# A change to a kernel

A Trainium2 kernel in raw Bass. Each change is traced through the code before it is run; then its result is given, and at the end why.

## The inputs

From the reference program:

~~~python
kernel_name = 'mk_seq_preln_d1_jaxref_r8_32d78f'
~~~

The reference program's inputs, by name, type and shape:

~~~text
L0_attn_inputs: float32 [8, 512, 128]
L0_attn_ln1_g: float32 [128]
L0_attn_ln1_b: float32 [128]
L0_attn_Wq: float32 [128, 16, 8]
L0_attn_Wk: float32 [128, 16, 8]
L0_attn_Wv: float32 [128, 16, 8]
L0_attn_Whq: float32 [16, 8, 32]
L0_attn_Whk: float32 [16, 8, 32]
L0_attn_Wo: float32 [16, 8, 128]
L0_attn_ln2_g: float32 [128]
L0_attn_ln2_b: float32 [128]
L0_attn_W1: float32 [128, 512]
L0_attn_b1: float32 [512]
L0_attn_W2: float32 [512, 128]
L0_attn_b2: float32 [128]
L0_ffn_wqkv: float32 [2, 128, 1536]
L0_ffn_q_scale: float32 [2, 64]
L0_ffn_k_scale: float32 [2, 64]
L0_ffn_wo: float32 [2, 512, 128]
L0_ffn_ln_g: float32 [2, 128]
L0_ffn_ln_b: float32 [2, 128]
L0_ffn_w1: float32 [2, 128, 682]
L0_ffn_b1: float32 [2, 682]
L0_ffn_w2: float32 [2, 341, 128]
L0_ffn_b2: float32 [2, 128]
~~~

## The kernel

This version passes the check below. Parts that the changes do not touch are left out, as marked.

~~~python
from contextlib import ExitStack
import numpy as np
import concourse.bass as bass
from concourse import mybir
ALU = mybir.AluOpType
ACT = mybir.ActivationFunctionType
AX = mybir.AxisListType
F32 = mybir.dt.float32
F16 = mybir.dt.float16
BF16 = mybir.dt.bfloat16
P = 128
B, S, D = 8, 512, 128
DEPTH = 2
TPB = S // P
NT = B * TPB
H, DH, NB = 16, 8, 32
MLP = 512
SHIFT = 64.0
# ... lines 19 to 25 stand in the diff
LAST_SLOT = B * SLOTS + 6
LOOP_FROM = 24
LOOP_TURNS = 3
LOOP_TO = LOOP_FROM + LOOP_TURNS * PAIR
TILE_SLOTS = 5
def streams(n):
    s = {}
    x = n + LEAD_SCORES
    s["scores"] = x if 0 <= x < B * SLOTS else None
    x = n + LEAD_MAX
    s["max"] = x if 0 <= x < B * SLOTS else None
    s["exp"] = n if 0 <= n < B * SLOTS else None
    s["pv"] = n // 2 - 1 if n % 2 == 0 and 2 <= n <= B * SLOTS else None
    s["out"] = n // UNITS - 1 if n % UNITS == 0 and UNITS <= n <= B * SLOTS else None
    prep, k = (n + LEAD_PREP) // SLOTS, (n + LEAD_PREP) % SLOTS
    s["prep"] = [] if not 0 <= prep < B else [
        (prep * TPB + t, k - TILE_SLOTS * t) for t in range(TPB) if 0 <= k - TILE_SLOTS * t <= 11]
    return s
def bench_uses(n):
    s = streams(n)
    uses = []
    for step, at in (("stack_q0", 8), ("stack_q1", 9), ("stack_k0", 10), ("stack_k1", 11),
                     ("xn", 0), ("qkv", 1), ("clq", 2), ("clk", 3)):
        uses += [(step, tile) for tile, k in s["prep"] if k == at]
    x = n - UNITS - 1
    if x % UNITS == 0 and 0 <= x // UNITS < B * 4:
        uses.append(("heads_out", x // UNITS))
    x = n - SLOTS - 3
    if x % SLOTS == 0 and 0 <= x // SLOTS < B:
        uses.append(("att_t", x // SLOTS))
    x = n - SLOTS - 5
    if x % SLOTS == 0 and 0 <= x // SLOTS < B:
        uses.append(("proj", x // SLOTS))
    x = n + 5
    if x % UNITS == 0 and 0 <= x // UNITS < B * 4:
# ... lines 61 to 71 stand in the diff
        slot(n, 0)
    with eng.Fori(0, LOOP_TURNS) as turn:
        for n in range(LOOP_FROM, LOOP_FROM + PAIR):
            slot(n, turn)
# ... lines 76 to 83 stand in the diff
            eng.wait_ge(sem, count)
    else:
        assert count > 0
        eng.wait_ge(sem, turn * per_pair + count)
def tile_at(turn, tile):
    return tile if isinstance(turn, int) else turn * (2 * TPB) + tile
def build(nc, a, debug=None):
    with ExitStack() as ctx:
        a["semaphores"] = ctx
        def sb(name, shape, dt=F32, c=ctx):
            return c.enter_context(nc.sbuf_tensor(name, shape, dt))
        X = sb("X", [P, NT, D])
        Z = sb("Z", [P, NT, D])
# ... lines 97 to 150 left out
        for side in range(2):
# ... lines 152 to 174 left out
def normalise_input(nc, a, X, Z, R1):
    x_tiles = a["x"].rearrange("b (t p) d -> p b t d", p=P)
    with ExitStack() as ctx:
        def sb(name, shape, dt=F32):
            return ctx.enter_context(nc.sbuf_tensor(name, shape, dt))
        def sem(name):
            return a["semaphores"].enter_context(nc.semaphore(name))
# ... lines 182 to 202 left out
        def _(dve):
            nc.vector.memset(eps[:, 0:1], 1e-5)
            nc.vector.memset(eps[:, 1:2], 1e-6).then_inc(eps_set, 1)
            for b in range(B):
                dve.wait_ge(loaded[b], 16)
                for t in range(b * TPB, (b + 1) * TPB):
                    nc.vector.bn_stats(stats[:, t, :], X[:, t, :]).then_inc(stats_done, 1)
# ... lines 210 to 216 left out
            nc.vector.reciprocal(r0[:], dev[:]).then_inc(r0_done, 1)
            dve.wait_ge(r0_done, 1)
            nc.vector.tensor_tensor(var1[:], r0[:], r0[:], ALU.mult).then_inc(r0_sq_done, 1)
            dve.wait_ge(r0_sq_done, 1)
            nc.vector.tensor_tensor(var1[:], var1[:], moments[:, :, 1], ALU.mult).then_inc(var1_done, 1)
# ... lines 222 to 229 left out
        def _(act):
            act.wait_ge(eps_set, 1)
            act.wait_ge(moments_done, 1)
            nc.scalar.activation(dev[:], moments[:, :, 1], ACT.Sqrt, bias=eps[:, 0:1]).then_inc(dev_done, 1)
            act.wait_ge(var1_done, 1)
            nc.scalar.activation(dev1[:], var1[:], ACT.Sqrt, bias=eps[:, 1:2]).then_inc(dev_done, 1)
def clustered_attention(nc, a, Z, R1):
    with ExitStack() as ctx:
        def sb(name, shape, dt=F32):
            return ctx.enter_context(nc.sbuf_tensor(name, shape, dt))
        def ps(name, shape, dt=F32):
            return ctx.enter_context(nc.psum_tensor(name, shape, dt))
        def sem(name):
            return a["semaphores"].enter_context(nc.semaphore(name))
        ident = sb("ident", [P, P])
        ident16 = sb("ident16", [P, P], F16)
        w_qkv = sb("w_qkv", [P, 3, D])
        w_qT = sb("w_qT", [P, 2, D])
        w_hash = sb("w_hash", [P, 2, H * NB])
        w_cl = sb("w_cl", [P, 2, H * NB])
        w_o = sb("w_o", [P, D])
        ln1 = sb("ln1", [P, 2])
        xn = sb("xn", [P, 2, D])
        xnT = sb("xnT", [P, 2, P])
        qkv = sb("qkv", [P, 2, 3, D])
        cl = sb("cl", [P, 2, 2, H * NB])
        cl_max = sb("cl_max", [P, 2, 2, H])
        cl_sum = sb("cl_sum", [P, 2, 2, H])
        cl_inv = sb("cl_inv", [P, 2, 2, H])
        stack_tok = sb("stack_tok", [P, 2, H, P], F16)
        stack = sb("stack", [P, 2, 2, H, S], F16)
        v_pad = sb("v_pad", [P, 2, TPB, H, 32])
        row_max = sb("row_max", [P, 2, TPB, 4])
        shift_tok = sb("shift_tok", [P, TPB, 2, 4], F16)
        shift_row = sb("shift_row", [8, S], F16)
        prob = sb("prob", [P, 4, 4, S])
        heads_raw = sb("heads_raw", [P, S])
# ... lines 267 to 277 stand in the diff
            block = setup.enter_context(nc.Block())
            loads = [(ident[:], a["ident"]), (ident16[:], a["ident16"]),
                     (w_qkv[:, 0, :], a["wq"]), (w_qkv[:, 1, :], a["wk"]), (w_qkv[:, 2, :], a["wv"]),
                     (w_qT[:, 0, :], a["wqT"]), (w_qT[:, 1, :], a["wkT"]),
                     (w_hash[:, 0, :], a["whq"]), (w_hash[:, 1, :], a["whk"]),
                     (w_o[:], a["wo"]), (ln1[:, 0:1], a["ln1_g"]), (ln1[:, 1:2], a["ln1_b"])]
            @block.sync
            def _(sp):
                for dst, src in loads:
                    sp.dma_start(dst, src).then_inc(w_loaded, 16)
            @block.tensor
            def _(pe):
                pe.wait_ge(w_loaded, 16 * len(loads))
# ... lines 291 to 294 left out
            def _(dve):
                nc.vector.memset(stack_tok[:], 0.0).then_inc(folded, 1)
                nc.vector.memset(v_pad[:], 0.0).then_inc(folded, 1)
# ... lines 298 to 304 left out
        bench_filled = sem("bench_filled")
        proj_added = sem("proj_added")
        xn_made = sem("xn_made")
        xnT_made = sem("xnT_made")
        qkv_made = sem("qkv_made")
        cl_max_made = sem("cl_max_made")
        cl_sub_made = sem("cl_sub_made")
        cl_exp_made = sem("cl_exp_made")
        cl_sum_made = sem("cl_sum_made")
        cl_inv_made = sem("cl_inv_made")
        cl_scaled = sem("cl_scaled")
        cl_share_made = sem("cl_share_made")
        hi_made = sem("hi_made")
        lo_made = sem("lo_made")
        v_made = sem("v_made")
        stack_made = sem("stack_made")
        max_scored = sem("max_scored")
        max_made = sem("max_made")
        shift_hi_made = sem("shift_hi_made")
        shift_made = sem("shift_made")
        shift_row_made = sem("shift_row_made")
        shift_placed = sem("shift_placed")
        scored = sem("scored")
        exp_made = sem("exp_made")
        pv_made = sem("pv_made")
        heads_moved = sem("heads_moved")
        inv_made = sem("inv_made")
        att_made = sem("att_made")
        att_T_made = sem("att_T_made")
        block = ctx.enter_context(nc.Block())
        def filled(eng, n, turn, use):
            wait(eng, bench_filled, BENCH_ORDER[(n, use)] + 1, turn, BENCH_PER_PAIR)
        @block.tensor
        def _(pe):
            def bench_is_free(n, turn, use):
                if before(n, use) is None:
                    return
                step, x = before(n, use)
                if step == "xn":
                    wait(pe, xnT_made, x + 1, turn, 2 * TPB)
                elif step == "qkv":
                    wait(pe, qkv_made, x + 1, turn, 2 * TPB)
                elif step in ("clq", "clk"):
                    wait(pe, cl_sub_made, 2 * x + (step == "clk") + 1, turn, 4 * TPB)
                elif step[:5] == "stack":
                    wait(pe, stack_made, 4 * x + STACKS.index(step) + 1, turn, 8 * TPB)
                elif step == "heads_out":
                    wait(pe, att_made, x + 1, turn, 8)
                elif step == "att_t":
                    wait(pe, att_T_made, x + 1, turn, 2)
                elif step == "proj":
# ... lines 356 to 445 stand in the diff
                    if k == 0:
                        wait(dve, xnT_made, tile - 1, turn, 2 * TPB)
                        T = tile_at(turn, tile)
# ... lines 449 to 515 stand in the diff
                        c = 2 * tile + side
                        if k == 4 + side:
                            wait(dve, cl_exp_made, c + 1, turn, 4 * TPB)
                            nc.vector.tensor_reduce(cl_sum[:, par, side, :],
                                                    cl[:, par, side].rearrange("p (h n) -> p h n", n=NB),
                                                    AX.X, ALU.add).then_inc(cl_sum_made, 1)
# ... lines 522 to 531 stand in the diff
                            wait(dve, stack_made, 4 * (tile - 1) + 2 * side + 2, turn, 8 * TPB)
                            share = cl[:, par, side].rearrange("p (h n) -> p h n", n=NB)
                            for dst in ((0, 2 * NB) if side == 0 else (0, NB)):
                                nc.vector.tensor_copy(stack_tok[:, side, :, dst:dst + NB], share)
                            feat = qkv[:, par, side].rearrange("p (h f) -> p h f", f=DH)
                            for dst in ((96, 112) if side == 0 else (96, 104)):
                                ins = nc.vector.tensor_copy(stack_tok[:, side, :, dst:dst + DH], feat)
                            ins.then_inc(hi_made, 1)
# ... lines 540 to 574 stand in the diff
                            wait(act, cl_sub_made, 2 * tile + side + 1, turn, 4 * TPB)
                            e = cl[:, tile % 2, side]
                            nc.scalar.activation(e, e, ACT.Exp).then_inc(cl_exp_made, 1)
                    if k == 9:
                        wait(act, qkv_made, tile + 1, turn, 2 * TPB)
                        wait(act, pv_made, 16 * (tile // TPB - 1), turn, PAIR // 2)
                        nc.scalar.activation(v_pad[:, tile // TPB % 2, tile % TPB, :, 0:DH],
                                             qkv[:, tile % 2, 2].rearrange("p (h f) -> p h f", f=DH),
                                             ACT.Copy).then_inc(v_made, 1)
            over_slots(act, slot)
        @block.gpsimd
        def _(pool):
            def slot(n, turn):
                for tile, k in streams(n)["prep"]:
                    par = tile % 2
                    for side in range(2):
                        c = 2 * tile + side
# ... lines 592 to 598 stand in the diff
                        if k == 6 + side:
                            wait(pool, hi_made, c + 1, turn, 4 * TPB)
                            lo = NB if side == 0 else 2 * NB
                            nc.gpsimd.tensor_tensor(stack_tok[:, side, :, lo:lo + NB], share,
                                                    stack_tok[:, side, :, 0:NB], ALU.subtract)
                            lo = 104 if side == 0 else 112
                            nc.gpsimd.tensor_tensor(stack_tok[:, side, :, lo:lo + DH], feat,
                                                    stack_tok[:, side, :, 96:96 + DH],
                                                    ALU.subtract).then_inc(lo_made, 1)
            over_slots(pool, slot)
        @block.sync
        def _(sp):
            def slot(n, turn):
                for step, g in bench_uses(n):
                    if step == "shift":
                        wait(sp, shift_row_made, g + 1, turn, 8)
                        heads = slice(4 * (g % 4), 4 * (g % 4) + 4)
                        for part in range(2):
                            sp.dma_start(stack[120 + part:121 + part, g // 4 % 2, 0, heads, :],
                                         shift_row[4 * part:4 * part + 4, :]).then_inc(shift_placed, 16)
# ... lines 619 to 637 left out
def token_moments(nc, a, src, mean, inv_dev, eps, tag):
    with ExitStack() as ctx:
        def sb(name, shape, dt=F32):
            return ctx.enter_context(nc.sbuf_tensor(tag + name, shape, dt))
        def sem(name):
            return a["semaphores"].enter_context(nc.semaphore(tag + name))
# ... lines 644 to 668 left out
def attention_mlp(nc, a, X, Z, mean, inv_dev):
    MC = MLP // P
    with ExitStack() as ctx:
        def sb(name, shape, dt=F32):
            return ctx.enter_context(nc.sbuf_tensor("mlp_" + name, shape, dt))
        def ps(name, shape, dt=F32):
            return ctx.enter_context(nc.psum_tensor("mlp_" + name, shape, dt))
        def sem(name):
            return a["semaphores"].enter_context(nc.semaphore("mlp_" + name))
        ident = sb("ident", [P, P])
# ... lines 679 to 706 left out
        def tiles(buf, b, turn):
            first = b * TPB if isinstance(turn, int) else turn * (2 * TPB) + b * TPB
# ... lines 709 to 745 left out
            def slot(n, turn):
                b = n - 1
                if 0 <= b < B:
                    wait(pool, added, b - 1, turn, 2)
                    nc.gpsimd.tensor_tensor(base[:, b % 2], tiles(X, b, turn), tiles(Z, b, turn),
                                            ALU.add).then_inc(base_half, 1)
                    wait(pool, base_half, b + 1, turn, 2)
                    nc.gpsimd.tensor_tensor(base[:, b % 2], base[:, b % 2],
                                            b2_rows[:].unsqueeze(1).to_broadcast([P, TPB, D]),
                                            ALU.add).then_inc(base_made, 1)
            run(pool, slot)
        @block.scalar
        def _(act):
            act.wait_ge(loaded, all_loaded)
            def slot(n, turn):
                b = n
                if b < B:
                    wait(act, turned, b + 1, turn, 2)
                    wait(act, h_filled, MC * (b - 1), turn, 2 * MC)
                    nc.scalar.activation(yT[:, b % 2, :], t_ps[:], ACT.Identity, bias=ln2[:, 1:2],
                                         scale=ln2[:, 0:1]).then_inc(yT_made, 1)
                b = n - 1
                if 0 <= b < B:
                    for c in (0, 2):
                        wait(act, h_filled, MC * b + c + 1, turn, 2 * MC)
                        wait(act, o_filled, b - 1, turn, 2)
                        nc.scalar.activation(hid[:, b % 2, c, :], h_ps[:, c, :], ACT.Relu,
                                             bias=b1[:, c:c + 1]).then_inc(h_act, 1)
            run(act, slot)
        @block.tensor
        def _(pe):
            pe.wait_ge(loaded, all_loaded)
            def slot(n, turn):
                b = n
                if b < B:
                    wait(pe, y_made, b + 1, turn, 2)
                    wait(pe, yT_made, b, turn, 2)
                    for t in range(TPB):
                        mm = nc.tensor.transpose(t_ps[:, t * P:(t + 1) * P], y[:, b % 2, t, :], ident[:])
# ... lines 785 to 793 left out
                if 0 <= b < B:
# ... lines 795 to 797 left out
                    for t in range(TPB):
                        for c in range(MC):
                            mm = nc.tensor.matmul(o_ps[:, t * D:(t + 1) * D],
# ... lines 801 to 804 left out
def turn_tokens(nc, a, X, mean, inv_dev, XT):
    with ExitStack() as ctx:
        def sem(name):
            return a["semaphores"].enter_context(nc.semaphore("turn_" + name))
        ident = ctx.enter_context(nc.sbuf_tensor("turn_ident", [P, P], F32))
# ... lines 810 to 820 left out
            def slot(n, turn):
                wait(dve, turned, n - 1, turn, 2)
                for t in range(TPB):
                    T = n * TPB + t if isinstance(turn, int) else turn * (2 * TPB) + n * TPB + t
                    ins = nc.vector.tensor_scalar(w[:, n % 2, t, :], flat(X[:, bass.ds(T, 1), :]),
                                                  mean[:, bass.ds(T, 1)], inv_dev[:, bass.ds(T, 1)],
                                                  ALU.subtract, ALU.mult)
                ins.then_inc(made, 1)
            run(dve, slot)
        @block.tensor
        def _(pe):
            pe.wait_ge(loaded, 16)
            def slot(n, turn):
                wait(pe, made, n + 1, turn, 2)
                wait(pe, moved, n - 1, turn, 2)
                for t in range(TPB):
                    mm = nc.tensor.transpose(t_ps[:, n % 2, t * P:(t + 1) * P], w[:, n % 2, t, :], ident[:])
                mm.then_inc(turned, 1)
# ... lines 839 to 841 left out
            def slot(n, turn):
                wait(act, turned, n + 1, turn, 2)
                b = n if isinstance(turn, int) else turn * 2 + n
                nc.scalar.activation(flat(XT[:, bass.ds(b, 1), :]), t_ps[:, n % 2, :], ACT.Copy).then_inc(moved, 1)
# ... lines 846 to 851 left out
def local_attention(nc, a, layer, XT, C, VAR):
    tag = f"la{layer}_"
    with ExitStack() as ctx:
        def sb(name, shape, dt=F32):
            return ctx.enter_context(nc.sbuf_tensor(tag + name, shape, dt))
        def ps(name, shape, dt=F32):
            return ctx.enter_context(nc.psum_tensor(tag + name, shape, dt))
        def sem(name):
            return a["layer_semaphores"](tag + name)
        ident = sb("ident", [P, P])
# ... lines 862 to 885 left out
        prob = sb("prob", [P, 2, 4, 2 * P])
# ... lines 887 to 905 left out
        v_made = sem("v_made")
# ... lines 907 to 914 left out
        nt1, nt2, nt3, inv_made = sem("newton1"), sem("newton2"), sem("newton3"), sem("inv_made")
        q_gain_made = sem("q_gain_made")
        s_filled = sem("s_filled")
        max_made = sem("max_made")
        bias_made = sem("bias_made")
        exp_made = sem("exp_made")
# ... lines 921 to 985 left out
            def transpose(T, use, turn):
                r = ring_index(T, use)
                ring_free(r, turn)
                if use == 3:
                    wait(pe, added_rot, 2 * T + 1, turn, 16)
                else:
                    wait(pe, k_scaled, T + 1, turn, 8)
                for c in range(4):
                    mm = nc.tensor.transpose(ring_ps[:, r % 2, c * P:(c + 1) * P],
                                             turned[:, T % 2, use - 3, c * P:(c + 1) * P], ident[:])
                mm.then_inc(ring_filled, 1)
# ... lines 997 to 1286 left out
            def slot(n, turn):
                T = n - 1
                if 0 <= T < NT:
                    for side in range(2):
                        wait(pool, rot_read, 2 * T + side + 1, turn, 16)
                        r = ring_index(T - 2, 3 + side)
                        if T >= 2:
                            wait(pool, ring_filled, r + 1 - missing(r), turn, RING)
                        nc.gpsimd.tensor_tensor(turned[:, T % 2, side], plain[:, side], swapped[:, side],
                                                ALU.add).then_inc(added_rot, 1)
                    wait(pool, inv_made, T + 1, turn, 8)
                    wait(pool, added_rot, 2 * T + 2, turn, 16)
                    k = turned[:, T % 2, 1].rearrange("p (h f) -> p h f", f=LD)
                    nc.gpsimd.tensor_tensor(k, k, inv[:, T % 2, LH:2 * LH].unsqueeze(2).to_broadcast([P, LH, LD]),
                                            ALU.mult).then_inc(k_scaled, 1)
# ... lines 1302 to 1310 left out
        def ps(name, shape, dt=F32):
            return ctx.enter_context(nc.psum_tensor(tag + name, shape, dt))
# ... lines 1313 to 1327 left out
        dev_made, inv_made, div_made, hn_made = sem("dev"), sem("inv"), sem("div"), sem("hn")
# ... lines 1329 to 1384 left out
            def slot(n, turn):
                b = n
                if b < B:
                    for i, (_, m) in enumerate(HC):
                        wait(act, g_filled, NC * b + i + 1, turn, 2 * NC)
                        wait(act, prod_made, NC * (b - 1), turn, 2 * NC)
                        nc.scalar.activation(gate[0:m, b % 2, i, :], g_ps[0:m, i, :], ACT.Gelu,
                                             bias=b1[0:m, 1, i:i + 1]).then_inc(gate_made, 1)
# ... lines 1393 to 1420 left out
        ident = ctx.enter_context(nc.sbuf_tensor("end_ident", [P, P], F32))
# ... lines 1422 to 1436 left out
            def slot(n, turn):
                wait(act, turned, n - 1, turn, 2)
                b = n if isinstance(turn, int) else turn * 2 + n
                nc.scalar.activation(xt[:, n % 2, :], flat(XT[:, bass.ds(b, 1), :]), ACT.Copy).then_inc(copied, 1)
# ... lines 1441 to 1444 left out
            def slot(n, turn):
                wait(pe, copied, n + 1, turn, 2)
                wait(pe, added, n - 1, turn, 2)
                for t in range(TPB):
                    mm = nc.tensor.transpose(t_ps[:, n % 2, t * P:(t + 1) * P],
                                             xt[:, n % 2, t * P:(t + 1) * P], ident[:])
                mm.then_inc(turned, 1)
# ... lines 1452 to 1454 left out
            def slot(n, turn):
                wait(dve, turned, n + 1, turn, 2)
                first = n * TPB if isinstance(turn, int) else turn * (2 * TPB) + n * TPB
                x = X[:, bass.ds(first, TPB), :]
                nc.vector.tensor_tensor(x, t_ps[:, n % 2, :].rearrange("p (t d) -> p t d", d=D), x,
                                        ALU.add).then_inc(added, 1)
            run(dve, slot)
def rotary_tables():
    half = np.arange(0, LD, 2, dtype=np.float32)
# ... lines 1464 to 1468 left out
    scale = (base[None, :] ** power[:, None]).astype(np.float32)
# ... lines 1470 to 1489 left out
~~~

## The check

Each version is built for the chip and then run in the instruction-level simulator with its race detector on. The run must end, and the outputs must be finite and agree with the reference within bounds. A version can fail by a data race, a semaphore race, a deadlock, NaN or inf, wrong values, a read of memory that it has not written, or a refusal by the build. The simulator fills memory that was never written with NaN and refuses most reads of bytes that still belong to an earlier tile.

## Change 1, to the kernel above

~~~diff
--- before.py
+++ after.py
@@ -19,7 +19,7 @@
 UNITS = 8
 SLOTS = 4 * UNITS
 PAIR = 2 * SLOTS
-LEAD_SCORES = 2
+LEAD_SCORES = 1
 LEAD_MAX = 13
 LEAD_PREP = 40
 FIRST_SLOT = -LEAD_PREP
@@ -61,11 +61,13 @@
         uses.append(("shift", x // UNITS))
     return uses
 STACKS = ("stack_q0", "stack_q1", "stack_k0", "stack_k1")
+VECTOR_EMPTIES = ("clq", "clk", "heads_out", "proj", "shift")
 BENCH_ORDER = {}
 for _n in range(FIRST_SLOT, LAST_SLOT):
     for _u in bench_uses(_n):
         BENCH_ORDER[(_n, _u)] = len(BENCH_ORDER)
 BENCH_LIST = list(BENCH_ORDER)
+BENCH_BANKS = 3
 BENCH_PER_PAIR = sum(len(bench_uses(n)) for n in range(LOOP_FROM, LOOP_FROM + PAIR))
 def over_slots(eng, slot):
     for n in range(FIRST_SLOT, LOOP_FROM):
@@ -76,8 +78,10 @@
     for n in range(LOOP_TO, LAST_SLOT):
         slot(n, 0)
 def before(n, use):
-    order = BENCH_ORDER[(n, use)]
-    return BENCH_LIST[order - 1][1] if order else None
+    order = BENCH_ORDER[(n, use)] - BENCH_BANKS
+    return BENCH_LIST[order][1] if order >= 0 else None
+def bank_of(n, use):
+    return BENCH_ORDER[(n, use)] % BENCH_BANKS
 def wait(eng, sem, count, turn=0, per_pair=0):
     if isinstance(turn, int):
         if count > 0:
@@ -267,11 +271,10 @@
         inv_sum = sb("inv_sum", [P, TPB, 4])
         att_tok = sb("att_tok", [P, TPB, H, DH])
         att_T = sb("att_T", [P, S])
-        scores_ps = ps("scores_ps", [P, 2, 2, S])
+        scores_ps = ps("scores_ps", [P, 2, S])
         max_ps = ps("max_ps", [P, 2, S])
         heads_ps = ps("heads_ps", [P, S])
-        bench = ps("bench", [P, S])
-        bench16 = bench[:].bitcast(F16)
+        bench_ps = ps("bench", [P, BENCH_BANKS, S])
         with ExitStack() as setup:
             w_loaded = a["semaphores"].enter_context(nc.semaphore("w_loaded"))
             folded = a["semaphores"].enter_context(nc.semaphore("folded"))
@@ -356,90 +359,130 @@
                     wait(pe, proj_added, x + 1, turn, 2)
                 elif step == "shift":
                     wait(pe, shift_row_made, x + 1, turn, 8)
-            def slot(n, turn):
-                s = streams(n)
-                if s["scores"] is not None:
-                    u = s["scores"]
-                    par, g, kt, pr = u // SLOTS % 2, u // UNITS % 4, u % UNITS // 2, u % 2
-                    if u % UNITS == 0:
-                        wait(pe, shift_placed, 32 * (u // UNITS + 1), turn, 32 * 8)
-                    wait(pe, exp_made, u - 1, turn, PAIR)
-                    for i in range(2):
-                        h = 4 * g + 2 * pr + i
-                        mm = nc.tensor.matmul(scores_ps[:, u % 2, i, :],
-                                              stack[:, par, 1, h, kt * P:(kt + 1) * P],
-                                              stack[:, par, 0, h, :], start=True, stop=True)
-                    mm.then_inc(scored, 1)
-                if s["max"] is not None:
-                    u = s["max"]
-                    par, g, w = u // SLOTS % 2, u // UNITS % 4, u % UNITS
-                    h = 4 * g + w // 2
-                    if u % SLOTS == 0:
-                        wait(pe, stack_made, 16 * (u // SLOTS + 1), turn, 16 * 2)
-                    for i in range(2):
-                        qt = 2 * (w % 2) + i
-                        wait(pe, max_made, 2 * u + i - 1, turn, 2 * PAIR)
-                        nc.tensor.matmul(max_ps[:, i, :], stack[:, par, 0, h, qt * P:(qt + 1) * P],
-                                         stack[:, par, 1, h, :], start=True, stop=True).then_inc(max_scored, 1)
+            def make_scores(u, i, turn):
+                par, g, kt, pr = u // SLOTS % 2, u // UNITS % 4, u % UNITS // 2, u % 2
+                if u % UNITS == 0 and i == 0:
+                    wait(pe, shift_placed, 32 * (u // UNITS + 1), turn, 32 * 8)
+                wait(pe, exp_made, 2 * u + i - 1, turn, 2 * PAIR)
+                h = 4 * g + 2 * pr + i
+                nc.tensor.matmul(scores_ps[:, i, :], stack[:, par, 1, h, kt * P:(kt + 1) * P],
+                                 stack[:, par, 0, h, :], start=True, stop=True).then_inc(scored, 1)
+            def make_max_scores(u, i, turn):
+                par, g, w = u // SLOTS % 2, u // UNITS % 4, u % UNITS
+                h = 4 * g + w // 2
+                if u % SLOTS == 0 and i == 0:
+                    wait(pe, stack_made, 16 * (u // SLOTS + 1), turn, 16 * 2)
+                qt = 2 * (w % 2) + i
+                wait(pe, max_made, 2 * u + i - 1, turn, 2 * PAIR)
+                nc.tensor.matmul(max_ps[:, i, :], stack[:, par, 0, h, qt * P:(qt + 1) * P],
+                                 stack[:, par, 1, h, :], start=True, stop=True).then_inc(max_scored, 1)
+            def weight_values(c, turn):
+                par, g, kt = c // 16 % 2, c // 4 % 4, c % 4
+                wait(pe, exp_made, 4 * c + 4, turn, 2 * PAIR)
+                if kt == 0:
+                    wait(pe, heads_moved, c // 4, turn, 8)
+                    if g == 0:
+                        wait(pe, v_made, TPB * (c // 16 + 1), turn, 2 * TPB)
+                for j in range(4):
+                    mm = nc.tensor.matmul(heads_ps[32 * j:32 * j + 32, :],
+                                          v_pad[:, par, kt, 4 * g + j, :],
+                                          prob[:, c % 4, j, :],
+                                          start=(kt == 0), stop=(kt == 3))
+                mm.then_inc(pv_made, 1)
+            def fill_bench(n, turn, use):
+                bench = bench_ps[:, bank_of(n, use), :]
+                bench16 = bench.bitcast(F16)
+                bench_is_free(n, turn, use)
+                step, x = use
+                if step == "xn":
+                    wait(pe, xn_made, x + 1, turn, 2 * TPB)
+                    mm = nc.tensor.transpose(bench[:, 0:P], xn[:, x % 2, :], ident[:])
+                elif step == "qkv":
+                    wait(pe, xnT_made, x + 1, turn, 2 * TPB)
+                    mm = nc.tensor.matmul(bench[:, 0:3 * D], xnT[:, x % 2, :],
+                                          w_qkv[:].rearrange("p a b -> p (a b)"), start=True, stop=True)
+                elif step in ("clq", "clk"):
+                    mm = nc.tensor.matmul(bench, xnT[:, x % 2, :], w_cl[:, step == "clk", :],
+                                          start=True, stop=True)
+                elif step[:5] == "stack":
+                    side, half = int(step[6] == "k"), int(step[7])
+                    wait(pe, hi_made, 2 * x + side + 1, turn, 4 * TPB)
+                    wait(pe, lo_made, 2 * x + side + 1, turn, 4 * TPB)
+                    for i in range(8):
+                        mm = nc.tensor.transpose(bench16[:, i * P:(i + 1) * P],
+                                                 stack_tok[:, side, 8 * half + i, :], ident16[:])
+                elif step == "heads_out":
+                    wait(pe, heads_moved, x + 1, turn, 8)
+                    for qt in range(TPB):
+                        mm = nc.tensor.transpose(bench[:, qt * P:(qt + 1) * P],
+                                                 heads_raw[:, qt * P:(qt + 1) * P], ident[:])
+                elif step == "att_t":
+                    wait(pe, att_made, 4 * (x + 1), turn, 8)
+                    for qt in range(TPB):
+                        mm = nc.tensor.transpose(bench[:, qt * P:(qt + 1) * P],
+                                                 att_tok[:, qt].rearrange("p h f -> p (h f)"), ident[:])
+                elif step == "proj":
+                    wait(pe, att_T_made, x + 1, turn, 2)
+                    for qt in range(TPB):
+                        mm = nc.tensor.matmul(bench[:, qt * D:(qt + 1) * D],
+                                              att_T[:, qt * P:(qt + 1) * P], w_o[:],
+                                              start=True, stop=True)
+                elif step == "shift":
+                    wait(pe, shift_made, x + 1, turn, 8)
+                    for qt in range(TPB):
+                        mm = nc.tensor.transpose(bench16[0:8, qt * P:(qt + 1) * P],
+                                                 shift_tok[:, qt].rearrange("p s j -> p (s j)"), ident16[:])
+                mm.then_inc(bench_filled, 1)
+            def slot(n, turn):
+                s, uses = streams(n), bench_uses(n)
                 if s["pv"] is not None:
-                    c = s["pv"]
-                    par, g, kt = c // 16 % 2, c // 4 % 4, c % 4
-                    wait(pe, exp_made, 2 * c + 2, turn, PAIR)
-                    if kt == 0:
-                        wait(pe, heads_moved, c // 4, turn, 8)
-                        if g == 0:
-                            wait(pe, v_made, TPB * (c // 16 + 1), turn, 2 * TPB)
-                    for j in range(4):
-                        mm = nc.tensor.matmul(heads_ps[32 * j:32 * j + 32, :],
-                                              v_pad[:, par, kt, 4 * g + j, :],
-                                              prob[:, c % 4, j, :],
-                                              start=(kt == 0), stop=(kt == 3))
-                    mm.then_inc(pv_made, 1)
-                for use in bench_uses(n):
-                    bench_is_free(n, turn, use)
-                    step, x = use
-                    if step == "xn":
-                        wait(pe, xn_made, x + 1, turn, 2 * TPB)
-                        mm = nc.tensor.transpose(bench[:, 0:P], xn[:, x % 2, :], ident[:])
-                    elif step == "qkv":
-                        wait(pe, xnT_made, x + 1, turn, 2 * TPB)
-                        mm = nc.tensor.matmul(bench[:, 0:3 * D], xnT[:, x % 2, :],
-                                              w_qkv[:].rearrange("p a b -> p (a b)"), start=True, stop=True)
-                    elif step in ("clq", "clk"):
-                        mm = nc.tensor.matmul(bench[:], xnT[:, x % 2, :], w_cl[:, step == "clk", :],
-                                              start=True, stop=True)
-                    elif step[:5] == "stack":
-                        side, half = int(step[6] == "k"), int(step[7])
-                        wait(pe, hi_made, 2 * x + side + 1, turn, 4 * TPB)
-                        wait(pe, lo_made, 2 * x + side + 1, turn, 4 * TPB)
-                        for i in range(8):
-                            mm = nc.tensor.transpose(bench16[:, i * P:(i + 1) * P],
-                                                     stack_tok[:, side, 8 * half + i, :], ident16[:])
-                    elif step == "heads_out":
-                        wait(pe, heads_moved, x + 1, turn, 8)
-                        for qt in range(TPB):
-                            mm = nc.tensor.transpose(bench[:, qt * P:(qt + 1) * P],
-                                                     heads_raw[:, qt * P:(qt + 1) * P], ident[:])
-                    elif step == "att_t":
-                        wait(pe, att_made, 4 * (x + 1), turn, 8)
-                        for qt in range(TPB):
-                            mm = nc.tensor.transpose(bench[:, qt * P:(qt + 1) * P],
-                                                     att_tok[:, qt].rearrange("p h f -> p (h f)"), ident[:])
-                    elif step == "proj":
-                        wait(pe, att_T_made, x + 1, turn, 2)
-                        for qt in range(TPB):
-                            mm = nc.tensor.matmul(bench[:, qt * D:(qt + 1) * D],
-                                                  att_T[:, qt * P:(qt + 1) * P], w_o[:],
-                                                  start=True, stop=True)
-                    elif step == "shift":
-                        wait(pe, shift_made, x + 1, turn, 8)
-                        for qt in range(TPB):
-                            mm = nc.tensor.transpose(bench16[0:8, qt * P:(qt + 1) * P],
-                                                     shift_tok[:, qt].rearrange("p s j -> p (s j)"), ident16[:])
-                    mm.then_inc(bench_filled, 1)
+                    weight_values(s["pv"], turn)
+                for i in range(2):
+                    if i < len(uses):
+                        fill_bench(n, turn, uses[i])
+                    if s["max"] is not None:
+                        make_max_scores(s["max"], i, turn)
+                    if s["scores"] is not None:
+                        make_scores(s["scores"], i, turn)
+                for use in uses[2:]:
+                    fill_bench(n, turn, use)
             over_slots(pe, slot)
         @block.vector
         def _(dve):
+            def empty_bench(n, turn, use):
+                step, x = use
+                bench = bench_ps[:, bank_of(n, use), :]
+                filled(dve, n, turn, use)
+                if step in ("clq", "clk"):
+                    side = int(step == "clk")
+                    c = 2 * x + side
+                    scores = bench.rearrange("p (h n) -> p h n", n=NB)
+                    nc.vector.tensor_reduce(cl_max[:, x % 2, side, :], scores, AX.X,
+                                            ALU.max).then_inc(cl_max_made, 1)
+                    wait(dve, cl_max_made, c + 1, turn, 4 * TPB)
+                    wait(dve, lo_made, c - 3, turn, 4 * TPB)
+                    nc.vector.tensor_tensor(
+                        cl[:, x % 2, side].rearrange("p (h n) -> p h n", n=NB), scores,
+                        cl_max[:, x % 2, side, :].unsqueeze(2).to_broadcast([P, H, NB]),
+                        ALU.subtract).then_inc(cl_sub_made, 1)
+                elif step == "heads_out":
+                    v = bench.rearrange("p (q j f) -> p q j f", q=TPB, j=4)
+                    nc.vector.reciprocal(inv_sum[:], v[:, :, :, DH]).then_inc(inv_made, 1)
+                    wait(dve, inv_made, x + 1, turn, 8)
+                    if x % 4 == 0:
+                        wait(dve, att_T_made, x // 4, turn, 2)
+                    nc.vector.tensor_tensor(att_tok[:, :, 4 * (x % 4):4 * (x % 4) + 4, :],
+                                            v[:, :, :, 0:DH],
+                                            inv_sum[:].unsqueeze(3).to_broadcast([P, TPB, 4, DH]),
+                                            ALU.mult).then_inc(att_made, 1)
+                elif step == "proj":
+                    first = x * TPB if isinstance(turn, int) else turn * (2 * TPB) + x * TPB
+                    zz = Z[:, bass.ds(first, TPB), :]
+                    nc.vector.tensor_tensor(zz, bench.rearrange("p (t d) -> p t d", d=D), zz,
+                                            ALU.add).then_inc(proj_added, 1)
+                elif step == "shift":
+                    wait(dve, shift_placed, 32 * x, turn, 32 * 8)
+                    nc.vector.tensor_copy(shift_row[:], bench.bitcast(F16)[0:8, 0:S]).then_inc(shift_row_made, 1)
             def slot(n, turn):
                 s = streams(n)
                 for tile, k in s["prep"]:
@@ -449,67 +492,29 @@
                         nc.vector.tensor_scalar(xn[:, tile % 2, :],
                                                 Z[:, bass.ds(T, 1), :].rearrange("p t d -> p (t d)"),
                                                 R1[:, bass.ds(T, 1)], None, ALU.mult).then_inc(xn_made, 1)
-                if s["max"] is not None:
-                    u = s["max"]
-                    w, grp = u % UNITS, u // UNITS
-                    for i in range(2):
+                uses = [use for use in bench_uses(n) if use[0] in VECTOR_EMPTIES]
+                for i in range(2):
+                    if s["max"] is not None:
+                        u = s["max"]
+                        w, grp = u % UNITS, u // UNITS
                         wait(dve, max_scored, 2 * u + i + 1, turn, 2 * PAIR)
                         qt = 2 * (w % 2) + i
                         nc.vector.tensor_reduce(row_max[:, grp % 2, qt, w // 2:w // 2 + 1],
                                                 max_ps[:, i, :], AX.X, ALU.max).then_inc(max_made, 1)
-                    if w == UNITS - 1:
-                        wait(dve, max_made, 16 * (grp + 1), turn, 16 * 8)
-                        wait(dve, shift_row_made, grp, turn, 8)
-                        nc.vector.tensor_scalar(shift_tok[:, :, 0, :], row_max[:, grp % 2], 1.0 / SHIFT,
-                                                None, ALU.mult).then_inc(shift_hi_made, 1)
-                        wait(dve, shift_hi_made, grp + 1, turn, 8)
-                        nc.vector.scalar_tensor_tensor(out=shift_tok[:, :, 1, :], in0=row_max[:, grp % 2],
-                                                       scalar=1.0 / SHIFT, in1=shift_tok[:, :, 0, :],
-                                                       op0=ALU.mult, op1=ALU.subtract).then_inc(shift_made, 1)
-                for use in bench_uses(n):
-                    step, x = use
-                    if step in ("clq", "clk"):
-                        side = int(step == "clk")
-                        c = 2 * x + side
-                        filled(dve, n, turn, use)
-                        scores = bench[:].rearrange("p (h n) -> p h n", n=NB)
-                        nc.vector.tensor_reduce(cl_max[:, x % 2, side, :], scores, AX.X,
-                                                ALU.max).then_inc(cl_max_made, 1)
-                        wait(dve, cl_max_made, c + 1, turn, 4 * TPB)
-                        wait(dve, lo_made, c - 3, turn, 4 * TPB)
-                        nc.vector.tensor_tensor(
-                            cl[:, x % 2, side].rearrange("p (h n) -> p h n", n=NB), scores,
-                            cl_max[:, x % 2, side, :].unsqueeze(2).to_broadcast([P, H, NB]),
-                            ALU.subtract).then_inc(cl_sub_made, 1)
-                    elif step[:5] == "stack":
-                        side, half = int(step[6] == "k"), int(step[7])
-                        filled(dve, n, turn, use)
-                        if x % TPB == 0 and side == 0 and half == 0:
-                            wait(dve, scored, SLOTS * (x // TPB - 1), turn, PAIR)
-                        nc.vector.tensor_copy(
-                            stack[:, x // TPB % 2, side, 8 * half:8 * half + 8, x % TPB * P:(x % TPB + 1) * P],
-                            bench16.rearrange("p (h t) -> p h t", h=8)).then_inc(stack_made, 1)
-                    elif step == "heads_out":
-                        filled(dve, n, turn, use)
-                        v = bench[:].rearrange("p (q j f) -> p q j f", q=TPB, j=4)
-                        nc.vector.reciprocal(inv_sum[:], v[:, :, :, DH]).then_inc(inv_made, 1)
-                        wait(dve, inv_made, x + 1, turn, 8)
-                        if x % 4 == 0:
-                            wait(dve, att_T_made, x // 4, turn, 2)
-                        nc.vector.tensor_tensor(att_tok[:, :, 4 * (x % 4):4 * (x % 4) + 4, :],
-                                                v[:, :, :, 0:DH],
-                                                inv_sum[:].unsqueeze(3).to_broadcast([P, TPB, 4, DH]),
-                                                ALU.mult).then_inc(att_made, 1)
-                    elif step == "proj":
-                        filled(dve, n, turn, use)
-                        first = x * TPB if isinstance(turn, int) else turn * (2 * TPB) + x * TPB
-                        zz = Z[:, bass.ds(first, TPB), :]
-                        nc.vector.tensor_tensor(zz, bench[:].rearrange("p (t d) -> p t d", d=D), zz,
-                                                ALU.add).then_inc(proj_added, 1)
-                    elif step == "shift":
-                        filled(dve, n, turn, use)
-                        wait(dve, shift_placed, 32 * x, turn, 32 * 8)
-                        nc.vector.tensor_copy(shift_row[:], bench16[0:8, 0:S]).then_inc(shift_row_made, 1)
+                    if i < len(uses):
+                        empty_bench(n, turn, uses[i])
+                for use in uses[2:]:
+                    empty_bench(n, turn, use)
+                if s["max"] is not None and s["max"] % UNITS == UNITS - 1:
+                    grp = s["max"] // UNITS
+                    wait(dve, max_made, 16 * (grp + 1), turn, 16 * 8)
+                    wait(dve, shift_row_made, grp, turn, 8)
+                    nc.vector.tensor_scalar(shift_tok[:, :, 0, :], row_max[:, grp % 2], 1.0 / SHIFT,
+                                            None, ALU.mult).then_inc(shift_hi_made, 1)
+                    wait(dve, shift_hi_made, grp + 1, turn, 8)
+                    nc.vector.scalar_tensor_tensor(out=shift_tok[:, :, 1, :], in0=row_max[:, grp % 2],
+                                                   scalar=1.0 / SHIFT, in1=shift_tok[:, :, 0, :],
+                                                   op0=ALU.mult, op1=ALU.subtract).then_inc(shift_made, 1)
                 for tile, k in s["prep"]:
                     par = tile % 2
                     for side in range(2):
@@ -522,10 +527,10 @@
                             wait(dve, cl_sum_made, c + 1, turn, 4 * TPB)
                             nc.vector.reciprocal(cl_inv[:, par, side, :],
                                                  cl_sum[:, par, side, :]).then_inc(cl_inv_made, 1)
-                            wait(dve, cl_inv_made, c + 1, turn, 4 * TPB)
-                            nc.vector.tensor_scalar(cl_inv[:, par, side, :], cl_inv[:, par, side, :],
-                                                    0.1 if side == 0 else 1.0, None,
-                                                    ALU.mult).then_inc(cl_scaled, 1)
+                            if side == 0:
+                                wait(dve, cl_inv_made, c + 1, turn, 4 * TPB)
+                                nc.vector.tensor_scalar(cl_inv[:, par, side, :], cl_inv[:, par, side, :],
+                                                        0.1, None, ALU.mult).then_inc(cl_scaled, 1)
                         if k == 6 + side:
                             at = 4 * tile + side
                             wait(dve, cl_share_made, c + 1, turn, 4 * TPB)
@@ -540,35 +545,47 @@
             over_slots(dve, slot)
         @block.scalar
         def _(act):
+            def exponentiate(u, i, turn):
+                kt_all, pr = u // 2, u % 2
+                wait(act, scored, 2 * u + i + 1, turn, 2 * PAIR)
+                wait(act, pv_made, kt_all - 3, turn, PAIR // 2)
+                nc.scalar.activation(prob[:, kt_all % 4, 2 * pr + i, :], scores_ps[:, i, :],
+                                     ACT.Exp).then_inc(exp_made, 1)
+            def empty_bench(n, turn, use):
+                step, x = use
+                bench = bench_ps[:, bank_of(n, use), :]
+                filled(act, n, turn, use)
+                if step == "xn":
+                    nc.scalar.activation(xnT[:, x % 2, :], bench[:, 0:P], ACT.Identity,
+                                         bias=ln1[:, 1:2], scale=ln1[:, 0:1]).then_inc(xnT_made, 1)
+                elif step == "qkv":
+                    wait(act, v_made, x - 1, turn, 2 * TPB)
+                    wait(act, lo_made, 2 * x - 2, turn, 4 * TPB)
+                    nc.scalar.activation(qkv[:, x % 2].rearrange("p a b -> p (a b)"), bench[:, 0:3 * D],
+                                         ACT.Copy).then_inc(qkv_made, 1)
+                elif step == "att_t":
+                    nc.scalar.activation(att_T[:], bench, ACT.Copy).then_inc(att_T_made, 1)
+                else:
+                    side, half = int(step[6] == "k"), int(step[7])
+                    if x % TPB == 0 and side == 0 and half == 0:
+                        wait(act, scored, 2 * SLOTS * (x // TPB - 1), turn, 2 * PAIR)
+                    nc.scalar.activation(
+                        stack[:, x // TPB % 2, side, 8 * half:8 * half + 8, x % TPB * P:(x % TPB + 1) * P],
+                        bench.bitcast(F16).rearrange("p (h t) -> p h t", h=8),
+                        ACT.Copy).then_inc(stack_made, 1)
             def slot(n, turn):
                 s = streams(n)
-                if s["exp"] is not None:
-                    u = s["exp"]
-                    kt_all, pr = u // 2, u % 2
-                    wait(act, scored, u + 1, turn, PAIR)
-                    wait(act, pv_made, kt_all - 3, turn, PAIR // 2)
-                    nc.scalar.activation(prob[:, kt_all % 4, 2 * pr:2 * pr + 2, :], scores_ps[:, u % 2],
-                                         ACT.Exp).then_inc(exp_made, 1)
+                uses = [use for use in bench_uses(n) if use[0] not in VECTOR_EMPTIES]
+                for i in range(2):
+                    if s["exp"] is not None:
+                        exponentiate(s["exp"], i, turn)
+                    if i < len(uses):
+                        empty_bench(n, turn, uses[i])
                 if s["out"] is not None:
                     g = s["out"]
                     wait(act, pv_made, 4 * (g + 1), turn, PAIR // 2)
                     wait(act, att_made, g, turn, 8)
                     nc.scalar.activation(heads_raw[:], heads_ps[:], ACT.Copy).then_inc(heads_moved, 1)
-                for use in bench_uses(n):
-                    step, x = use
-                    if step == "xn":
-                        filled(act, n, turn, use)
-                        nc.scalar.activation(xnT[:, x % 2, :], bench[:, 0:P], ACT.Identity,
-                                             bias=ln1[:, 1:2], scale=ln1[:, 0:1]).then_inc(xnT_made, 1)
-                    elif step == "qkv":
-                        filled(act, n, turn, use)
-                        wait(act, v_made, x - 1, turn, 2 * TPB)
-                        wait(act, lo_made, 2 * x - 2, turn, 4 * TPB)
-                        nc.scalar.activation(qkv[:, x % 2].rearrange("p a b -> p (a b)"), bench[:, 0:3 * D],
-                                             ACT.Copy).then_inc(qkv_made, 1)
-                    elif step == "att_t":
-                        filled(act, n, turn, use)
-                        nc.scalar.activation(att_T[:], bench[:], ACT.Copy).then_inc(att_T_made, 1)
                 for tile, k in s["prep"]:
                     for side in range(2):
                         if k == 3 + side:
@@ -592,7 +609,10 @@
                         share = cl[:, par, side].rearrange("p (h n) -> p h n", n=NB)
                         feat = qkv[:, par, side].rearrange("p (h f) -> p h f", f=DH)
                         if k == 4 + side:
-                            wait(pool, cl_scaled, c + 1, turn, 4 * TPB)
+                            if side == 0:
+                                wait(pool, cl_scaled, tile + 1, turn, 2 * TPB)
+                            else:
+                                wait(pool, cl_inv_made, c + 1, turn, 4 * TPB)
                             nc.gpsimd.tensor_tensor(
                                 share, share, cl_inv[:, par, side, :].unsqueeze(2).to_broadcast([P, H, NB]),
                                 ALU.mult).then_inc(cl_share_made, 1)
~~~

### Trace

1. Hunks in order.
 - `LEAD_SCORES` 2 to 1: PE makes scores for u = n+1.
 - `VECTOR_EMPTIES`, `BENCH_BANKS = 3`, `before` three uses back, and `bank_of`.
 - PSUM: `scores_ps` [P,2,S], `bench_ps` [P,3,S].
 - PE: scores, max and bench work split into halves; `scored` and `exp_made` now count halves.
 - DVE: loses the stack copies, interleaves bench work with max, and computes the shift after the bench uses.
 - `cl_scaled` only for side 0.
 - ACT: exp per half, and takes the stack copies.
 - Pool: waits `cl_scaled` or `cl_inv_made` by side.

2. PSUM space. One [P,S] fp32 row is 2 KiB, one bank. Scores 2 + max 2 + heads 1 + bench 3 = 8 banks, exactly the eight the Trainium skill gives. Before, it was 4+2+1+1. It fits, and every buffer slice is a bank of its own.

3. Does the bank rotation survive the register loop? `bank_of` is static in n, so `BENCH_PER_PAIR` must be a multiple of 3. A pair has 8 tiles × 8 prep uses = 64, heads_out 8, att_t 2, proj 2, shift 8: 84 = 3·28. The bank of a use is the same on each turn.

4. Is the three-back use at the loop start the steady one? Slots 17..23: k = (17+40)%32 = 25, tile t=3 at 10, gives stack_k0, then heads_out (x=8). Slot 18 gives stack_k1, slot 19 shift, slots 20–23 nothing. So xn at slot 24 follows heads_out, stack_k1, shift, as it does at slot 88. att_t and proj (n ≡ 3, 5 mod 32) fall outside those slots. The tail is static: prep stops at n = 216 = 24+192, which is `LOOP_TO`, so absolute orders agree.

5. Does a fill wait for the last reader of its bank? xn waits `xnT_made`, qkv `qkv_made`, clq/clk `cl_sub_made` (the second and last read of that bank), stack `stack_made`, heads_out `att_made` (also the last), att_t, proj and shift their own. Each waited engine instruction is the last reader, so PE never writes a bank under a reader. Counts such as `4 * x + STACKS.index(step) + 1` match ACT's order, since tile t's stacks are at k=5t+8..11 and tile t+1's at 5t+13..16.

6. Scores. PE (u,i) waits `exp_made >= 2u+i-1`; exp (u-1,i) is increment 2(u-1)+i+1 = 2u+i-1. Exact. u=0 needs none; u=1,i=1 needs 2, both halves of u=0. u=25 in the loop needs 49 and 50. ACT waits `scored >= 2u+i+1`, also exact. pv of chunk c covers u=2c, 2c+1, four halves: `4 * c + 4`. `prob[:, c % 4]` is rewritten after `pv_made >= kt_all-3`, chunk kt-4.

7. Deadlock: PE slot n's `make_scores(n+1, 1)` needs exp(n,1), which ACT issues after its own `uses[0]` of slot n. That use must be PE's index 0 or 1, because PE fills `uses[2:]` later. Could a scalar-emptied use come first at index 2? `bench_uses` lists stacks, xn and qkv before clq/clk, and prep gives at most two uses a slot (k=8, 13 and 18: stack_q0 and clk; k=10 and 15: stack_k0 and xn; k=11 and 16: stack_k1 and qkv). att_t at n≡3 mod 32 has k=11: [stack_k1, qkv, att_t, shift], so ACT's first is index 0. Late slots without prep: att_t comes first, at index 0. No cycle.

8. The four-use slot: shift waits for the bank of stack_k1 in the same slot. ACT empties that between exp(n,0) and exp(n,1), with PE having filled it first. At index 2, att_t waits on the previous slot's last use. Both resolve.

9. DVE side: `empty_bench(uses[0])` now stands before the second max. If that use is at PE index 2, DVE waits until PE has passed both max halves. PE's max half i waits `max_made >= 2u+i-1`, half i of slot u-1, so PE never needs DVE's max of the same slot. No cycle.

10. Shift moved behind the bench uses. `shift_tok` for group g is made at u=8g+7, n=8g-6; its fill is at n=8g-5, the next slot. The overwrite of `shift_tok` waits `shift_row_made >= grp`, made seven slots earlier. The row reaches `stack` before scores at n=8g-1 by `shift_placed 32(g+1)`, two DMAs of 16 per group, full counts.

11. Stack copies on ACT. First write of batch b waits `scored >= 64(b-1)`: all halves of batch b-2, PE slot 32b-34, against ACT slot 32b-32. Max reads of batch b-2 are issued earlier on PE, and the Trainium skill's TensorE page says matmuls complete in program order. Max of batch b waits `stack_made >= 16(b+1)`; last copy is at slot 32b-14, max at 32b-13. The shift DMA writes rows 120–121 after max, after those copies. ACT reading fp16 from PSUM and writing SBUF is allowed by the PSUM page; fp16 transposes of 8·128 elements fill whole words of the bank.

12. Orders the single bench used to give. xnT[x%2] rewritten: ACT waits for the fill of xn(x+2), later on PE than clk(x). `att_T`: its fill of b follows proj(b-1) on PE. `heads_raw`: ACT waits `att_made >= g`. `stack_tok`: DVE waits `4*(tile-1)+2*side+2`, now counted by ACT; at k=7 it needs stack_k1 of the prior tile, the slot before. clq reads xnT after qkv's own PE wait. Each has a semaphore of its own or TensorE's completion order.

13. `cl_scaled`: one per tile, waited `tile + 1` with 2·TPB = 8 per pair. Side 1 waits `cl_inv_made >= c+1`, 16 per pair. Multiplying by 1.0 was the identity. `cl_inv` rewrite two tiles later follows DVE's wait on `cl_share_made`.

14. Single incrementers: `bench_filled`, `scored` PE; `stack_made`, `exp_made` ACT; none of these is met by two sources. In-loop counts are positive: stack_q0 of tile 8 waits 64, heads_moved at c=12 waits 3.

15. One residue: `bench.bitcast(F16)` is now taken on a one-bank slice at an offset of one or two banks rather than on a whole tensor. The columns are contiguous and the halves are whole words; the builder's handling of that offset is not printed, so nothing is held against it.

16. Forecast: no fault found. The riskiest new access is ACT's exp(n,1) behind a bench emptying while PE waits on that exp; the order in `bench_uses` puts ACT's first use at index 0 or 1 and closes it. The rotation is closed by 84 being divisible by 3. The version is expected to pass.

Verdict before the run: it passes the check (chance of passing: 89 in 100).

### Result

The version deadlocked.

~~~text
DeadlockException: Deadlock detected!
simulate(): machine quiescent with 8 timeline(s) still parked — deadlock:
  Core 0: PE waits for ACT, ACT waits for PE.
  The program has branches, so an instruction said to be still to come may never run.
  Core 0: PE is stuck at I-1451 (EventSemaphore, just before kernel.py:412): att_T_made (Sem145) is 0 and must be >= 1. ACT I-6475 (Activation, kernel.py:567) would add 1, but comes 499 instructions after I-5577, where ACT is stuck; 1 more instruction would add to it.
  Core 0: ACT is stuck at I-5577 (Activation, kernel.py:572): bench_filled (Sem117) is 90 and must be >= 91. PE I-1067 (Matmult, kernel.py:399) adds 1 on each pass of its loop, and PE is stuck in that loop at I-1451; 97 more instructions would add to it.
  Core 0: SP is stuck at I-6916 (DMACopy, kernel.py:637): shift_row_made (Sem137) is 6 and must be >= 7. DVE I-3785 (TensorCopy, kernel.py:485) adds 1 on each pass of its loop, and DVE is stuck in that loop at I-3994; 11 more instructions would add to it.
  Core 0: PL is stuck at I-6787 (TensorTensor, kernel.py:616): cl_scaled (Sem127) is 10 and must be >= 11. DVE I-3799 (TensorScalarPtr, kernel.py:532) adds 1 on each pass of its loop, and DVE is stuck in that loop at I-3994; 7 more instructions would add to it.
  Core 0: DVE is stuck at I-3994 (TensorReduce, kernel.py:502): max_scored (Sem133) is 100 and must be >= 101. PE I-1071 (Matmult, kernel.py:377) a
~~~

## Trying a fix

PE needs `att_T_made` 1 and stands at 0; ACT needs `bench_filled` 91 and sees 90. Counting `bench_uses` gives 70 uses before slot 24. `att_t` of batch 0 has order 87 in slot 35, and `stack_q0` of tile 9 has order 90 in slot 37. Both use bank 0, so PE withholds fill 91 until `att_t` is emptied. In slot 35 ACT's filtered list is `stack_k1`, `qkv`, `att_t`, but the new `for i in range(2)` handles only two entries. ACT skips the third, reaches `stack_q0` and waits for fill 91. Unlike PE and DVE, ACT lacks the remainder loop over `uses[2:]`. SP, PL and DVE wait on the stalled work; DVE's line is cut. The repair must empty every ACT use, behind both exps as PE fills its remainder last.

~~~diff
--- before.py
+++ after.py
@@ -582,4 +582,6 @@
                     if i < len(uses):
                         empty_bench(n, turn, uses[i])
+                for use in uses[2:]:
+                    empty_bench(n, turn, use)
                 if s["out"] is not None:
                     g = s["out"]
~~~

ACT now empties `att_t` in slots 35 and 67 of each turn, so `att_T_made` advances once per batch and order 90 gets its bank. Both exps of the slot precede it, so PE can finish its score halves and reach index 2. No count or PSUM space changes. The remaining risk is a race or wrong value that the early deadlock hid, especially in the stack copies moved to ACT; the recounted waits cover those, so passing is likely. Chance of passing: 90 in 100.

The patched version passed the check.

The run confirms that the missing remainder loop was the whole obstacle in the simulator; the patched version was not run on a chip. The patch cures the fault: ACT now copies `att_t` out in the loop. The only wait it adds is that copy's own wait for its bench fill, and it gives up no part of the change; the third use stands behind both exps, where PE fills it. PE and DVE already have this loop, so no other place needs it.

## Why change 1 failed

The rule is that each engine must work through every use of its filtered list, here in the slot itself as no later slot takes up a leftover use, since a skipped use also skips its increment. Before the change, ACT ran `for use in bench_uses(n)` with no cap. By the code a chip would hang too (not run), as no reachable instruction raises the semaphore; the Trainium skill's page Debugging Trainium Hangs names unsatisfiable waits as a cause.

The trace in hindsight. Step 7 went wrong, and step 8 did not catch it. Step 7 wrote the deciding list itself, "[stack_k1, qkv, att_t, shift], so ACT's first is index 0", and then asked only where ACT's first use stands. Step 8 said of the four-use slot "Both resolve"; the two PE waits it names did resolve, but it did not ask whether `att_t` is then emptied. Neither counted ACT's share against the cap of two.

Step 5 assumed that each awaited increment is issued: it listed `att_t` among those with a wait of "their own" without checking that ACT reaches `att_T_made` in the loop. Step 12 relied on the same copy for `att_T`.

Step 16's "no fault found" and its forecast are therefore false; its "closes it" holds only for the one cycle it names, through exp(n,1). The arithmetic of steps 3, 4 and 6 recounts correctly, and the patched version passes with it unchanged.

To carry over. When a per-slot work list is split into a fixed number of interleaved halves, count the longest list on each engine after its own filter, and check that each engine has a remainder loop or never needs one.
